# A change to a kernel

A Trainium2 kernel in raw Bass. Each change is traced through the code before it is run; then its result is given, and at the end why.

## The inputs

The reference program's inputs, by name, type and shape:

~~~text
x: float32 [32, 64, 1024]
itok_B_0_2: int32 [32]
itok_B_0_15: int32 [32]
itok_B_0_7: int32 [32]
condB_coeff: float32 [32]
mask_Bx4096x4096_ik1: int32 [32, 1024, 1024]
L0_cond_W: float32 [1024, 1024]
L0_cond_lora_A: float32 [5, 1024, 32]
L0_cond_lora_B_w: float32 [1024, 32]
L1_cond_weights: float32 [16, 64, 64]
L2_cond_W: float32 [1024, 1024]
L2_cond_Wr: float32 [8, 1024]
L2_cond_A: float32 [8, 16, 1024]
L2_cond_B: float32 [8, 1024, 16]
L3_cond_W: float32 [1024, 1024]
L3_cond_b: float32 [1024]
~~~

## The kernel

This version passes the check below. Parts that the changes do not touch are left out, as marked.

~~~python
from contextlib import ExitStack
import concourse.bass as bass
from concourse import mybir
F32 = mybir.dt.float32
F32R = mybir.dt.float32r
BF16 = mybir.dt.bfloat16
I32 = mybir.dt.int32
U32 = mybir.dt.uint32
ALU = mybir.AluOpType
ACT = mybir.ActivationFunctionType
# ... lines 11 to 17 stand in the diff
    HALF = D // 2
    NEXT = m2ext.shape[1]
    E = 8
# ... lines 21 to 37 stand in the diff
        if offset is None:
            offset = place[0]
            size = 2 if dt == BF16 else 4
            for n in shape[1:]:
                size *= n
# ... lines 43 to 60 stand in the diff
    x_in, o = at("x_in", [P, D], F32)
    last_out = [at(f"last_out{h}", [P, HALF], F32, o + 4 * HALF * h)[0] for h in range(2)]
    yt, o_yt = at("yt", [P, KT, 2, P], F32R)
    bw_raw, _ = at("bw_raw", [P, KT, RL], F32, o_yt)
    out_sb, _ = at("out_sb", [P, HALF], F32)
    sign, o_ring = at("sign", [P, RING, 2, HALF], F32R)
    mask_in, _ = at("mask_in", [P, RING, 2, HALF], I32, o_ring)
    m0_hi, m0_lo, m0_raw = [], [], []
    for b in range(2):
        o = o_ring + 4 * D * (4 + 2 * b)
        m0_hi.append(at(f"m0_hi{b}", [P, KT, P], F32R, o)[0])
        m0_lo.append(at(f"m0_lo{b}", [P, KT, P], F32R, o + 4 * D)[0])
# ... lines 73 to 89 stand in the diff
    top, _ = at("top", [P, E], F32)
    top_at, _ = at("top_at", [P, E], U32)
    top_f, _ = at("top_f", [P, 2], F32)
    ex, _ = at("ex", [P, 1], F32)
    den, _ = at("den", [P, 1], F32)
    rden, _ = at("rden", [P, 1], F32)
    w_a, _ = at("w_a", [P, 1], F32)
    w_b, _ = at("w_b", [P, 1], F32)
    gate_a, _ = at("gate_a", [P, E], F32)
    gate_b, _ = at("gate_b", [P, E], F32)
    gates, _ = at("gates", [P, E], F32)
    assert place[0] <= nc.sbuf_top, place[0]
    ctx = ExitStack()
    with ctx:
        def bank(name):
            return ctx.enter_context(nc.psum_tensor(name, [P, 512], F32))
        def sem(name):
            return ctx.enter_context(nc.semaphore(name))
        r0, r1, r2 = bank("r0"), bank("r1"), bank("r2")
        c_ps = [bank("c0"), bank("c1")]
        d_base, d_m0, d_m1 = bank("d_base"), bank("d_m0"), bank("d_m1")
        set_ps = [[c_ps[0], c_ps[1], d_base], [r0, r1, r2]]
        back_ps = [d_base, d_m0, d_m1]
        spare_ps = [r0, r2, c_ps[0]]
        ident_ok = sem("ident_ok")
        tables_in = sem("tables_in")
        tables_ok = sem("tables_ok")
        m2_in = [sem(f"m2_in{k}") for k in range(KT)]
# ... lines 118 to 133 stand in the diff
        gt_done, gt_hi_ok, gt_lo_ok = sem("gt_done"), sem("gt_hi_ok"), sem("gt_lo_ok")
        x3_done, x3n_ok = sem("x3_done"), sem("x3n_ok")
        x3t_done, x3t_hi_ok, x3t_lo_ok = sem("x3t_done"), sem("x3t_hi_ok"), sem("x3t_lo_ok")
        mask_ok = [sem(f"mask_ok{s}") for s in range(RING)]
        sign_even, sign_odd, slice_used = sem("sign_even"), sem("sign_odd"), sem("slice_used")
        bias_in, out_step, out_ok, stored = sem("bias_in"), sem("out_step"), sem("out_ok"), sem("stored")
        x_v = x.rearrange("(n b) c f -> n (b c) f", b=2)
        out_v = out.rearrange("(n b) c (h f) -> n h (b c) f", b=2, h=2)
        mask_v = mask.rearrange("(n b) (k p) (h f) -> n h k p b f", b=2, p=P, h=2)
        bias_v = bias.rearrange("(h a f) -> h a f", h=2, a=1)
        w0_v = w0.rearrange("(k p) (i c) -> i p k c", p=P, c=P)
# ... lines 145 to 158 stand in the diff
            def load_x(t):
# ... lines 160 to 168 stand in the diff
                    .then_inc(mask_ok[s % RING], 16)
            def load_bias(half, out_sb=out_sb):
                sp.dma_start(out_sb[:, :], bias_v[half].to_broadcast([P, HALF])).then_inc(bias_in, 16)
            def store(q, half, out_sb=out_sb):
                sp.dma_start(pair_of(out_v[:, half], q).rearrange("a p f -> p (a f)"), out_sb[:, :])\
                    .then_inc(stored, 16)
            sp.dma_start(m0_raw[0][:, :, :], w0_v[0]).then_inc(m0_in[0], 16)
            for k in range(KT):
                sp.dma_start(m2_raw[:, k, :], m2_v[k]).then_inc(m2_in[k], 16)
# ... lines 178 to 206 stand in the diff
                    if s == 0 and not more:
                        load_bias(1, last_out[1])
# ... lines 209 to 216 stand in the diff
                    if s == 9:
                        sp.wait_ge(out_ok, 2 * q + 2)
                        store(q, 0, out_sb if more else last_out[0])
                    if s == 11 and more:
                        sp.wait_ge(stored, 16 * (2 * q + 1))
                        load_bias(1)
                sp.wait_ge(out_ok, 2 * q + 3)
                store(q, 1, out_sb if more else last_out[1])
                if prefetch:
                    sp.wait_ge(stored, 16 * (2 * q + 2))
                    load_bias(0)
                elif more:
                    sp.wait_ge(y_done, 2 * t + 2)
                    load_bias(0, last_out[0])
            with sp.Fori(1, PAIRS - 1) as t:
                iteration(t, True, True)
            iteration(PAIRS - 1, False, True)
            iteration(PAIRS, False, False)
            sp.wait_ge(stored, 16 * 2 * PAIRS)
        @block.gpsimd
        def _(pool):
            nc.gpsimd.memset(ident[:, :], 0.0).then_inc(ident_ok, 1)
            nc.gpsimd.memset(g[:, :], 0.0).then_inc(g_zero, 1)
            pool.wait_ge(ident_ok, 1)
            nc.gpsimd.affine_select(out=ident[:, :], in_=ident[:, :], compare_op=ALU.not_equal, fill=1.0,
                                    base=0, pattern=[[-1, P]], channel_multiplier=1).then_inc(ident_ok, 1)
        @block.scalar
# ... lines 244 to 260 stand in the diff
                act.wait_ge(m0_used, i + 1)
                for c in range(3):
                    w = cuts[c + 1] - cuts[c]
                    dst = pv_hi[:, bass.ds(i, 1), cuts[c]:cuts[c + 1]].rearrange("p a n -> p (a n)")
                    hi(dst, set_ps[j][c][:, 0:w]).then_inc(p_hi_ok, 1)
            with act.Fori(0, KT // 2 - 1) as i2:
                for j in range(2):
                    p_hi(2 * i2 + j, j)
                    act.wait_ge(m0_diag, 2 * i2 + j + 3)
                    hi(m0_hi[j][:, :, :], m0_raw[j][:, :, :]).then_inc(m0_hi_ok, 1)
            p_hi(KT - 2, 0)
            act.wait_ge(bw_in, 16)
            for c in range(3):
                ins = hi(m0_hi[0][:, :, RL * c:RL * c + RL], bw_raw[:, :, :], scale=0.5)
            ins.then_inc(m0_hi_ok, 1)
            p_hi(KT - 1, 1)
# ... lines 277 to 288 stand in the diff
                                     scale=2.0, bias=-1.0).then_inc(sign_odd, 1)
            def x3t_hi(t, h):
                act.wait_ge(x3t_done, 2 * t + h + 1)
                hi(x3t[:, 4 * h:4 * h + 4, 1:3, :],
                   r1[:, :].rearrange("p (k b n) -> p k b n", k=4, b=2)).then_inc(x3t_hi_ok, 1)
            def x3_out(t, h):
# ... lines 295 to 313 stand in the diff
                            .then_inc(ex_ok, 1)
                    if front and s == 12:
                        act.wait_ge(gt_done, t + 1)
                        hi(gt_hi[:, :], r2[:, 0:P]).then_inc(gt_hi_ok, 1)
                    if front and s == 13:
                        x3_out(t, 0)
                    if front and s == 15:
                        x3t_hi(t, 0)
# ... lines 322 to 339 stand in the diff
                return nc.vector.tensor_tensor(dst, src, hi_part.bitcast(F32), ALU.subtract)
            def add_diag(tile):
                return nc.vector.tensor_tensor(tile, tile, ident[:, :], ALU.add)
            dve.sem_inc(out_ok, 1)
            dve.wait_ge(ident_ok, 2)
            def m0_diagonal(i):
                dve.wait_ge(m0_in[i], 16)
                add_diag(m0_raw[i][:, i, :]).then_inc(m0_diag, 1)
            def m0_lower(i):
                dve.wait_ge(m0_hi_ok, i + 1)
                lo(m0_lo[i][:, :, :], m0_raw[i][:, :, :], m0_hi[i][:, :, :]).then_inc(m0_lo_ok, 1)
            def m2_diagonal(k):
                dve.wait_ge(m2_in[k], 16)
                add_diag(m2_raw[:, k, P * k:P * k + P]).then_inc(m2_diag, 1)
# ... lines 354 to 357 left out
            for k in range(KT):
                if k + 1 < KT:
                    m2_diagonal(k + 1)
                dve.wait_ge(m2_hi_ok, k + 1)
# ... lines 362 to 383 stand in the diff
                    dve.wait_ge(p_hi_ok, 3 * i + c + 1)
                    at_lo = pv_lo[:, bass.ds(i, 1), cuts[c]:cuts[c + 1]].rearrange("p a n -> p (a n)")
                    at_hi = pv_hi[:, bass.ds(i, 1), cuts[c]:cuts[c + 1]].rearrange("p a n -> p (a n)")
                    lo(at_lo, set_ps[j][c][:, 0:w], at_hi).then_inc(p_lo_ok, 1)
            with dve.Fori(0, KT // 2 - 1) as i2:
                for j in range(2):
                    p_lo(2 * i2 + j, j)
                    dve.wait_ge(m0_in[j], 16 * (i2 + 2))
                    add_diag(m0_raw[j][:, bass.ds(2 * i2 + j + 2, 1), :].rearrange("p a n -> p (a n)"))\
                        .then_inc(m0_diag, 1)
                    dve.wait_ge(m0_hi_ok, 2 * i2 + j + 3)
# ... lines 395 to 407 stand in the diff
            def y_lo(t, yh, ps):
                dve.wait_ge(y_hi_ok, 2 * t + yh + 1)
                lo(y_half(yh)[:, :, 1, :], in4(ps), y_half(yh)[:, :, 0, :]).then_inc(y_lo_ok, 1)
# ... lines 411 to 418 stand in the diff
                rows = bs[RL:2 * RL, cuts[c]:cuts[c + 1]]
                lo(rows, set_ps[0][c][RL:2 * RL, 0:w], rows).then_inc(p_lo_ok, 1)
            def to_sign(q, s):
                dve.wait_ge(mask_ok[s % RING], 16 * (2 * q + s // RING + 1))
                nc.vector.tensor_scalar(sign[:, s % RING, :, :], mask_in[:, s % RING, :, :], 2.0, -1.0,
                                        ALU.mult, ALU.add).then_inc(sign_even, 1)
            def x3t_lo(t, h):
                dve.wait_ge(x3t_hi_ok, 2 * t + h + 1)
                tiles = slice(4 * h, 4 * h + 4)
                ps = r1[:, :].rearrange("p (k b n) -> p k b n", k=4, b=2)
                lo(x3t[:, tiles, 0:4:3, :], ps, x3t[:, tiles, 1:3, :])
# ... lines 430 to 447 stand in the diff
                nc.vector.max(top[:, :], logits[:, :]).then_inc(route, 1)
                dve.wait_ge(route, 11 * t + 2).then_inc(top_wait, 1)
                nc.vector.max_index(top_at[:, :], top[:, :], logits[:, :]).then_inc(route, 1)
                dve.wait_ge(route, 11 * t + 3)
                nc.vector.tensor_copy(top_f[:, :], top_at[:, 0:2]).then_inc(route, 1)
            def route_gates(t):
                dve.wait_ge(ex_ok, t + 1)
                nc.vector.tensor_scalar(den[:, :], ex[:, :], 1.0, None, ALU.add).then_inc(route, 1)
# ... lines 456 to 458 left out
                nc.vector.tensor_scalar(w_a[:, :], rden[:, :], 2.0, None, ALU.mult).then_inc(route, 1)
                nc.vector.tensor_scalar(w_b[:, :], rden[:, :], ex[:, 0:1], 2.0, ALU.mult, ALU.mult)\
                    .then_inc(route, 1)
                dve.wait_ge(route, 11 * t + 8)
                nc.vector.tensor_scalar(gate_a[:, :], iota[:, :], top_f[:, 0:1], w_a[:, 0:1],
                                        ALU.is_equal, ALU.mult).then_inc(route, 1)
                nc.vector.tensor_scalar(gate_b[:, :], iota[:, :], top_f[:, 1:2], w_b[:, 0:1],
                                        ALU.is_equal, ALU.mult).then_inc(route, 1)
# ... lines 467 to 473 stand in the diff
                n = 4 * (2 * q + h)
                dve.wait_ge(slice_used, STEPS * q + KT * (h + 1))
                dve.wait_ge(bias_in, 16 * (2 * q + h + 1))
                nc.vector.tensor_tensor(out_sb[:, :], banks[0][:, :], out_sb[:, :], ALU.add).then_inc(out_step, 1)
                for part in range(2):
                    for b, ps in enumerate(banks[1:]):
                        mine = slice(TOK * b, TOK * b + TOK)
# ... lines 481 to 484 left out
                        ins = nc.vector.scalar_tensor_tensor(
                            out=out_sb[mine, :], in0=ps[TOK * part:TOK * part + TOK, :],
                            scalar=coeff_sb[mine, bass.ds(q, 1)], in1=out_sb[mine, :],
                            op0=ALU.mult, op1=ALU.add)
                        if part == 1 and b == 1:
                            ins.then_inc(out_ok, 1)
                        else:
                            ins.then_inc(out_step, 1)
# ... lines 493 to 501 stand in the diff
                    if front and s == 4:
                        pick_low(t)
                    if front and s == 6:
                        dve.wait_ge(low_hi_ok, t + 1)
                        rows = low_t[2 * RL:3 * RL, :]
                        lo(rows, r1[2 * RL:3 * RL, 0:P], rows).then_inc(low_lo_ok, 1)
                    if back and s == 7:
                        finish_half(q, 0, *((back_ps, out_sb) if front else (spare_ps, last_out[0])))
                    if front and s == 8:
                        route_top(t)
                    if front and s == 9:
                        route_gates(t)
# ... lines 514 to 519 stand in the diff
                        x3t_lo(t, 0)
# ... lines 521 to 530 stand in the diff
                if back:
                    finish_half(q, 1, back_ps, out_sb if front else last_out[1])
            iteration(0, True, False, True, True)
            with dve.Fori(1, PAIRS - 1) as t:
                iteration(t, True, True, True, True)
            iteration(PAIRS - 1, True, True, False, True)
            iteration(PAIRS, False, True, False, False)
# ... lines 538 to 544 stand in the diff
                        pe.wait_ge(m0_hi_ok, j + 1)
                        pe.wait_ge(m2_hi_ok, k + 1)
                    elif arriving and n == 1:
                        pe.wait_ge(m0_lo_ok, j + 1)
                    elif arriving:
# ... lines 550 to 574 stand in the diff
                    pe.wait_ge(g_ok, t + 1)
                for k in range(4):
                    n = P * (4 * yh + k)
# ... lines 578 to 613 stand in the diff
                    .then_inc(gt_done, 1)
            def turn_x3(t, h):
                pe.wait_ge(x3n_ok, 2 * t + h + 1)
                if h == 1:
                    pe.wait_ge(x3t_lo_ok, 2 * t + 1)
                for k in range(4):
                    ins = nc.tensor.transpose(r1[:, P * k:P * k + P], x3n[:, P * k:P * k + P], ident[:, :])
                ins.then_inc(x3t_done, 1)
            def back_step(q, s, banks):
                h, k = s // KT, s % KT
                cols = slice(HALF * h, HALF * h + HALF)
                if s == 0 and banks is back_ps:
                    pe.wait_ge(out_ok, 2 * q + 1)
                elif s == KT:
                    pe.wait_ge(out_ok, 2 * q + (2 if isinstance(q, bass.RuntimeValue) or q < PAIRS - 1 else 1))
                if s == 0 or s == 4:
                    pe.wait_ge(x3t_lo_ok, 2 * q + s // 4 + 1)
                pe.wait_ge(sign_even if s % 2 == 0 else sign_odd, STEPS // 2 * q + s // 2 + 1)
# ... lines 632 to 644 stand in the diff
                [("tail", 0)], [("x3", 1, 5)], [("turn", 0)], [("x3", 1, 6), ("x3", 1, 7), ("tail", 1)],
            ]
            alone = [("v", k) for k in range(KT)] + [("x3", 0, k) for k in range(3)] + [("low",)]
            alone += [("x3", 0, k) for k in range(3, 6)] + [("lora",), ("x3", 0, 6), ("x3", 0, 7)]
            alone += [("x3", 1, k) for k in range(6)] + [("gated",), ("x3", 1, 6), ("tail", 0), ("x3", 1, 7)]
            alone += [("tail", 1), ("turn", 0)]
            def front_work(t, item):
# ... lines 652 to 654 left out
                elif kind == "low":
# ... lines 656 to 660 left out
                elif kind == "gated":
# ... lines 662 to 664 left out
                else:
                    turn_x3(t, item[1])
# ... lines 667 to 675 stand in the diff
                        for item in fill[s]:
                            front_work(t, item)
                    elif s == 3:
                        turn_x3(q, 1)
# ... lines 680 to 692 stand in the diff
            pe.wait_ge(q_lo_ok, KT)
            with pe.Fori(1, PAIRS) as t:
                iteration(t, True)
            iteration(PAIRS, False)
def kernel(**inputs):
    import numpy as np
    import concourse.bacc as bacc
    from concourse.bass_utils import run_bass_kernel_spmd
    def arr(name):
        return np.asarray(inputs[name])
    x = arr("x")
    pairs = x.shape[0] // 2
    def per_token(a):
        return np.repeat(a.reshape(pairs, 2).T, 64, axis=0)
# ... lines 707 to 722 stand in the diff
        "w1": arr("L1_cond_weights"),
        "bias": arr("L3_cond_b"),
# ... lines 725 to 727 left out
    for name, a in arrays.items():
        a = np.ascontiguousarray(a)
        feed[f"in_{name}"] = a
        args[name] = nc.dram_tensor(f"in_{name}", a.shape, mybir.dt.from_np(a.dtype), kind="ExternalInput").ap()
    args["out"] = nc.dram_tensor("out_x", x.shape, F32, kind="ExternalOutput").ap()
    layers_kernel(nc, **args)
    result = run_bass_kernel_spmd(nc, [feed], core_ids=[0])
    return result.results[0]["out_x"]
~~~

## The check

Each version is built for the chip and then run in the instruction-level simulator with its race detector on. The run must end, and the outputs must be finite and agree with the reference within bounds. A version can fail by a data race, a semaphore race, a deadlock, NaN or inf, wrong values, a read of memory that it has not written, or a refusal by the build. The simulator fills memory that was never written with NaN and refuses most reads of bytes that still belong to an earlier tile.

## Change 1, to the kernel above

~~~diff
--- before.py
+++ after.py
@@ -11,7 +11,7 @@
 AX = mybir.AxisListType
 P = 128
 SCRATCH = 1024
-def layers_kernel(nc, x, cond, ids, coeff, mask, w0, bw, a_all, m2ext, b2, w3t, w1, bias, out):
+def layers_kernel(nc, x, picks, lang, coeff, mask, w0, bw, labelers, m2ext, b2, w3t, w1, bias, out):
     NB, TOK, D = x.shape
     PAIRS = NB // 2
     KT = D // P
@@ -21,17 +21,18 @@
     R = (NEXT - D - E) // E
     ER = E * R
     RL = bw.shape[1]
-    NL = a_all.shape[1] // RL
-    NPV = NEXT + NL * RL
-    V0 = D
-    NV = NPV - D
-    LOW0 = E + ER
+    NPV = NEXT + 2 * RL
+    NV = 256
+    V0 = NPV - NV
+    PX = D - V0
+    A0 = PX + E
+    LOW0 = A0 + ER
     STEPS = 2 * KT
     RING = 8
     AHEAD = 4
     LANG_BIAS = 5.0
     cuts = [0, 388, 774, NEXT]
-    assert NEXT == 1160 and NPV == 1320 and ER == P and STEPS == 16
+    assert NEXT == 1160 and NPV == 1224 and ER == P and 4 * RL == P and STEPS == 16
     base = nc.sbuf_base + (-nc.sbuf_base) % 32
     place = [base]
     def at(name, shape, dt, offset=None):
@@ -43,18 +44,24 @@
             place[0] += size + (-size) % 32
         return nc.alloc_sbuf_tensor_at(name, shape, dt, offset=offset), offset
     pv_hi, _ = at("pv_hi", [P, KT, NPV], F32R)
-    pv_lo, o = at("pv_lo", [P, KT, NPV], F32R)
-    pv_raw, _ = at("pv_raw", [P, KT, NPV], F32, o)
+    pv_lo, _ = at("pv_lo", [P, KT, NPV], F32R)
     bs, _ = at("bs", [P, NEXT], F32R)
-    q_hi, o_m2 = at("q_hi", [P, KT, D], F32R)
-    q_lo, o = at("q_lo", [P, KT, D], F32R)
-    q_raw, _ = at("q_raw", [P, KT, D], F32, o)
+    q_lo, o_m2 = at("q_lo", [P, KT, D], F32R)
+    q_raw, _ = at("q_raw", [P, KT, D], F32, o_m2)
+    x3n, _ = at("x3n", [P, HALF], F32)
+    gated, _ = at("gated", [P, E, R], F32)
+    low, _ = at("low", [P, 4, RL], F32)
+    gt_hi, _ = at("gt_hi", [P, P], F32R)
+    gt_lo, _ = at("gt_lo", [P, P], F32R)
+    o_m2_lo = o_m2 + 4 * KT * NEXT
+    assert place[0] <= o_m2_lo
+    place[0] = o_m2_lo
+    q_hi, _ = at("q_hi", [P, KT, D], F32R)
     x3t, _ = at("x3t", [P, KT, 6, TOK], F32R)
-    x3n, o_x3n = at("x3n", [P, HALF], F32)
     m2_hi, _ = at("m2_hi", [P, KT, NEXT], F32R, o_m2)
-    m2_lo, o = at("m2_lo", [P, KT, NEXT], F32R, o_m2 + 4 * KT * NEXT)
+    m2_lo, o = at("m2_lo", [P, KT, NEXT], F32R, o_m2_lo)
     m2_raw, _ = at("m2_raw", [P, KT, NEXT], F32, o)
-    assert o_m2 + 8 * KT * NEXT <= o_x3n + 2 * HALF
+    assert o_m2_lo + 4 * KT * NEXT <= place[0]
     b2_hi, _ = at("b2_hi", [P, D], F32R)
     b2_lo, o = at("b2_lo", [P, D], F32R)
     b2_raw, _ = at("b2_raw", [P, D], F32, o)
@@ -73,17 +80,12 @@
         m0_raw.append(at(f"m0_raw{b}", [P, KT, P], F32, o + 4 * D)[0])
     ident, _ = at("ident", [P, P], F32)
     g, _ = at("g", [P, P], F32)
-    low_all, o = at("low_all", [P, NL, RL], F32)
-    low, _ = at("low", [P, 3, RL], F32)
-    gated, _ = at("gated", [P, E, R], F32, o)
-    gt_hi, _ = at("gt_hi", [P, P], F32R, o)
-    gt_lo, _ = at("gt_lo", [P, P], F32R, o + 4 * P)
+    a_raw, _ = at("a_raw", [P, 2, KT, RL], F32)
     low_t, _ = at("low_t", [P, P], F32R)
-    cond_sb, _ = at("cond_sb", [1, NB], I32)
-    ids_i, _ = at("ids_i", [P, 2, PAIRS], I32, o_x3n + 2 * HALF)
-    ids_f, _ = at("ids_f", [P, 2, PAIRS], F32)
+    picks_sb, _ = at("picks_sb", [1, 2, NB], I32)
+    lang_i, _ = at("lang_i", [P, PAIRS], I32)
+    lang_f, _ = at("lang_f", [P, PAIRS], F32)
     coeff_sb, _ = at("coeff_sb", [P, PAIRS], F32)
-    lab_hot, _ = at("lab_hot", [P, PAIRS, NL], BF16)
     lang_hot, _ = at("lang_hot", [P, PAIRS, E], BF16)
     iota, _ = at("iota", [P, E], F32)
     logits, _ = at("logits", [P, E], F32)
@@ -118,16 +120,17 @@
         m2_diag, m2_hi_ok, m2_lo_ok = sem("m2_diag"), sem("m2_hi_ok"), sem("m2_lo_ok")
         m0_in = [sem("m0_in0"), sem("m0_in1")]
         m0_diag, m0_hi_ok, m0_lo_ok, m0_used = sem("m0_diag"), sem("m0_hi_ok"), sem("m0_lo_ok"), sem("m0_used")
+        m2_used = sem("m2_used")
         bw_in = sem("bw_in")
         p_hi_ok, p_lo_ok = sem("p_hi_ok"), sem("p_lo_ok")
-        av_in, av_hi_ok, av_lo_ok = sem("av_in"), sem("av_hi_ok"), sem("av_lo_ok")
+        a_in, a_hi_ok, a_lo_ok = sem("a_in"), sem("a_hi_ok"), sem("a_lo_ok")
         b2_in, b2_hi_ok, b2_lo_ok = sem("b2_in"), sem("b2_hi_ok"), sem("b2_lo_ok")
         q_in = [sem(f"q_in{k}") for k in range(KT)]
         q_diag, q_hi_ok, q_lo_ok = sem("q_diag"), sem("q_hi_ok"), sem("q_lo_ok")
         g_zero = sem("g_zero")
         x_ok, g_in, g_ok = sem("x_ok"), sem("g_in"), sem("g_ok")
         y_done, y_hi_ok, y_lo_ok = sem("y_done"), sem("y_hi_ok"), sem("y_lo_ok")
-        v_done, low_step, low_ok = sem("v_done"), sem("low_step"), sem("low_ok")
+        v_done, low_ok = sem("v_done"), sem("low_ok")
         low_t_done, low_hi_ok, low_lo_ok = sem("low_t_done"), sem("low_hi_ok"), sem("low_lo_ok")
         lora_done, route, ex_ok, gated_ok = sem("lora_done"), sem("route"), sem("ex_ok"), sem("gated_ok")
         top_wait = sem("top_wait")
@@ -145,14 +148,16 @@
         m2_v = m2ext.rearrange("(k p) n -> k p n", p=P)
         w3_v = w3t.rearrange("(k p) n -> k p n", p=P)
         bw_v = bw.rearrange("(k p) r -> p k r", p=P)
-        a_v = a_all.rearrange("(k p) n -> p k n", p=P)
         def pair_of(view, t):
             return view[bass.ds(t, 1)]
         def y_half(yh):
             return yt[:, 4 * yh:4 * yh + 4]
         def in4(ps):
             return ps[:, :].rearrange("p (k n) -> p k n", k=4)
-        q_at = {4: [0], 5: [1], 6: [2], 7: [3], 12: [4], 13: [5], 14: [6], 15: [7]}
+        def pair_a(tile):
+            return tile[:, :, NEXT:NPV].rearrange("p k (b r) -> p b k r", b=2)
+        q_first = [0]
+        q_at = {0: [1], 1: [2], 7: [3], 8: [], 12: [4], 13: [5], 14: [6], 15: [7]}
         block = ctx.enter_context(nc.Block())
         @block.sync
         def _(sp):
@@ -160,9 +165,15 @@
                 sp.dma_start(x_in[:, :], pair_of(x_v, t).rearrange("a p f -> p (a f)")).then_inc(x_ok, 16)
             def load_g(t):
                 for b in range(2):
-                    c = sp.value_load(cond_sb[0:1, bass.ds(2 * t + b, 1)], min_val=0, max_val=w1.shape[0] - 1)
+                    c = sp.value_load(picks_sb[0:1, 0, bass.ds(2 * t + b, 1)], min_val=0, max_val=w1.shape[0] - 1)
                     sp.dma_start(g[TOK * b:TOK * b + TOK, TOK * b:TOK * b + TOK],
                                  w1[bass.ds(c, 1)].rearrange("a c d -> c (a d)")).then_inc(g_in, 16)
+            def load_a(t):
+                for b in range(2):
+                    c = sp.value_load(picks_sb[0:1, 1, bass.ds(2 * t + b, 1)],
+                                      min_val=0, max_val=labelers.shape[0] - 1)
+                    sp.dma_start(a_raw[:, b, :, :].rearrange("p k r -> p (k r)"),
+                                 labelers[bass.ds(c, 1)].rearrange("a p n -> p (a n)")).then_inc(a_in, 16)
             def load_mask(q, s):
                 sp.dma_start(mask_in[:, s % RING, :, :],
                              pair_of(mask_v[:, s // KT, s % KT], q).rearrange("a p b f -> p (a b) f"))\
@@ -178,29 +189,31 @@
                 if k == 0:
                     sp.dma_start(m0_raw[1][:, :, :], w0_v[1]).then_inc(m0_in[1], 16)
             sp.dma_start(bw_raw[:, :, :], bw_v).then_inc(bw_in, 16)
-            sp.dma_start(pv_raw[:, :, NEXT:NPV], a_v).then_inc(av_in, 16)
             sp.dma_start(b2_raw[:, :], b2).then_inc(b2_in, 16)
+            sp.wait_ge(tables_in, 48)
+            load_a(0)
             load_x(0)
             with sp.Fori(1, KT // 2) as i2:
                 for j in range(2):
                     sp.wait_ge(m0_used, 2 * i2 + j - 1)
                     sp.dma_start(m0_raw[j][:, :, :],
                                  pair_of(w0_v, 2 * i2 + j).rearrange("a p k c -> p (a k) c")).then_inc(m0_in[j], 16)
-            sp.wait_ge(tables_in, 48)
             sp.wait_ge(g_zero, 1)
             load_g(0)
             load_bias(0)
             for s in range(4):
                 load_mask(0, s)
-            sp.wait_ge(m0_used, KT + 1)
             for k in range(KT):
+                sp.wait_ge(m2_used, k + 1)
                 sp.dma_start(q_raw[:, k, :], w3_v[k]).then_inc(q_in[k], 16)
+                if k == 5:
+                    sp.wait_ge(y_done, 2)
+                    load_x(1)
+                    load_g(1)
             for s in range(4, RING):
                 load_mask(0, s)
-            sp.wait_ge(y_done, 2)
-            load_x(1)
-            sp.wait_ge(g_ok, 1)
-            load_g(1)
+            sp.wait_ge(a_lo_ok, 1)
+            load_a(1)
             def iteration(t, prefetch, more):
                 q = t - 1
                 for s in range(STEPS):
@@ -209,8 +222,9 @@
                     if s == 3 and prefetch:
                         sp.wait_ge(y_done, 2 * t + 2)
                         load_x(t + 1)
-                        sp.wait_ge(g_ok, t + 1)
                         load_g(t + 1)
+                        sp.wait_ge(a_lo_ok, t + 1)
+                        load_a(t + 1)
                     if s < STEPS - RING or more:
                         sp.wait_ge(slice_used, STEPS * q + s + 1)
                         load_mask(q if s < STEPS - RING else q + 1, (s + RING) % STEPS)
@@ -244,17 +258,21 @@
         def _(act):
             def hi(dst, src, scale=1.0):
                 return nc.scalar.activation(dst, src, ACT.Copy, scale=scale)
-            act.dma_start(ids_i[:, :, :], ids).then_inc(tables_in, 16)
+            act.dma_start(picks_sb[:, :, :], picks.rearrange("(a i) n -> a i n", a=1)).then_inc(tables_in, 16)
+            act.dma_start(lang_i[:, :], lang).then_inc(tables_in, 16)
             act.dma_start(coeff_sb[:, :], coeff).then_inc(tables_in, 16)
-            act.dma_start(cond_sb[:, :], cond.rearrange("(a n) -> a n", a=1)).then_inc(tables_in, 16)
             for k in range(KT):
                 if k < 2:
                     act.wait_ge(m0_diag, k + 1)
                     hi(m0_hi[k][:, :, :], m0_raw[k][:, :, :]).then_inc(m0_hi_ok, 1)
                 act.wait_ge(m2_diag, k + 1)
                 hi(m2_hi[:, k, :], m2_raw[:, k, :]).then_inc(m2_hi_ok, 1)
-            act.wait_ge(av_in, 16)
-            hi(pv_hi[:, :, NEXT:NPV], pv_raw[:, :, NEXT:NPV]).then_inc(av_hi_ok, 1)
+            def a_hi(t):
+                act.wait_ge(a_in, 32 * (t + 1))
+                if not (isinstance(t, int) and t == 0):
+                    act.wait_ge(v_done, t)
+                hi(pair_a(pv_hi), a_raw[:, :, :, :]).then_inc(a_hi_ok, 1)
+            a_hi(0)
             act.wait_ge(b2_in, 16)
             hi(b2_hi[:, :], b2_raw[:, :]).then_inc(b2_hi_ok, 1)
             def p_hi(i, j):
@@ -277,12 +295,17 @@
             def y_hi(t, yh, ps):
                 act.wait_ge(y_done, 2 * t + yh + 1)
                 hi(y_half(yh)[:, :, 0, :], in4(ps)).then_inc(y_hi_ok, 1)
-            y_hi(0, 0, r0)
-            y_hi(0, 1, r2)
-            act.wait_ge(m0_used, KT + 1)
+            def q_upper(k):
+                act.wait_ge(q_diag, k + 1)
+                hi(q_hi[:, k, :], q_raw[:, k, :]).then_inc(q_hi_ok, 1)
+            y_hi(0, 0, r2)
+            y_hi(0, 1, r0)
+            for k in q_first:
+                q_upper(k)
+            act.wait_ge(m2_used, KT)
             for c in range(3):
                 w = cuts[c + 1] - cuts[c]
-                hi(bs[0:3 * RL, cuts[c]:cuts[c + 1]], set_ps[0][c][0:3 * RL, 0:w]).then_inc(p_hi_ok, 1)
+                hi(bs[:, cuts[c]:cuts[c + 1]], set_ps[0][c][:, 0:w]).then_inc(p_hi_ok, 1)
             def to_sign(q, s):
                 act.wait_ge(mask_ok[s % RING], 16 * (2 * q + s // RING + 1))
                 nc.scalar.activation(sign[:, s % RING, :, :], mask_in[:, s % RING, :, :], ACT.Copy,
@@ -295,19 +318,25 @@
                 act.wait_ge(x3_done, 2 * t + h + 1)
                 if h == 1:
                     act.wait_ge(x3t_done, 2 * t + 1)
-                nc.scalar.activation(x3n[:, :], c_ps[h][:, :], ACT.Copy).then_inc(x3n_ok, 1)
-            def iteration(t, front, back, more):
+                if h == 0:
+                    nc.scalar.activation(x3n[:, :], c_ps[0][:, :], ACT.Copy).then_inc(x3n_ok, 1)
+                else:
+                    nc.scalar.activation(x3n[:, 0:HALF - PX], c_ps[1][:, 0:HALF - PX], ACT.Copy)
+                    nc.scalar.activation(x3n[:, HALF - PX:HALF], r0[:, 0:PX], ACT.Copy).then_inc(x3n_ok, 1)
+            def iteration(t, front, back, prefetch, more):
                 q = t - 1
                 if front and back:
-                    y_hi(t, 0, r0)
+                    y_hi(t, 0, r2)
                     x3t_hi(q, 1)
-                    y_hi(t, 1, r2)
+                    y_hi(t, 1, r0)
                 for s in range(STEPS):
                     if back and s % 2 == 1 and (s + AHEAD < STEPS or more):
                         to_sign(q if s + AHEAD < STEPS else q + 1, (s + AHEAD) % STEPS)
                     if front and s == 6:
                         act.wait_ge(low_t_done, t + 1)
-                        hi(low_t[0:3 * RL, :], r1[0:3 * RL, 0:P]).then_inc(low_hi_ok, 1)
+                        hi(low_t[:, :], r1[:, 0:P]).then_inc(low_hi_ok, 1)
+                    if prefetch and s == 7:
+                        a_hi(t + 1)
                     if front and s == 9:
                         act.wait_ge(route, 11 * t + 2)
                         nc.scalar.activation(ex[:, :], top[:, 0:1], ACT.Exp, scale=-1.0, bias=top[:, 1:2])\
@@ -322,18 +351,17 @@
                     if back and not front and s == 3:
                         x3t_hi(q, 1)
                     for k in q_at.get(s, []) if not back else []:
-                        act.wait_ge(q_diag, k + 1)
-                        hi(q_hi[:, k, :], q_raw[:, k, :]).then_inc(q_hi_ok, 1)
+                        q_upper(k)
                 if front:
                     x3_out(t, 1)
                 if not back:
                     for s in range(1, AHEAD, 2):
                         to_sign(0, s)
-            iteration(0, True, False, True)
+            iteration(0, True, False, True, True)
             with act.Fori(1, PAIRS - 1) as t:
-                iteration(t, True, True, True)
-            iteration(PAIRS - 1, True, True, True)
-            iteration(PAIRS, False, True, False)
+                iteration(t, True, True, True, True)
+            iteration(PAIRS - 1, True, True, False, True)
+            iteration(PAIRS, False, True, False, False)
         @block.vector
         def _(dve):
             def lo(dst, src, hi_part):
@@ -362,22 +390,21 @@
                 lo(m2_lo[:, k, :], m2_raw[:, k, :], m2_hi[:, k, :]).then_inc(m2_lo_ok, 1)
                 if k == 0:
                     m0_lower(1)
-            dve.wait_ge(av_hi_ok, 1)
-            lo(pv_lo[:, :, NEXT:NPV], pv_raw[:, :, NEXT:NPV], pv_hi[:, :, NEXT:NPV]).then_inc(av_lo_ok, 1)
+            def a_lo(t):
+                dve.wait_ge(a_hi_ok, t + 1)
+                lo(pair_a(pv_lo), a_raw[:, :, :, :], pair_a(pv_hi)).then_inc(a_lo_ok, 1)
+            a_lo(0)
             dve.wait_ge(b2_hi_ok, 1)
             lo(b2_lo[:, :], b2_raw[:, :], b2_hi[:, :]).then_inc(b2_lo_ok, 1)
             dve.wait_ge(tables_in, 48)
-            nc.vector.tensor_copy(ids_f[:, :, :], ids_i[:, :, :]).then_inc(tables_ok, 1)
+            nc.vector.tensor_copy(lang_f[:, :], lang_i[:, :]).then_inc(tables_ok, 1)
             for e in range(E):
                 nc.vector.memset(iota[:, e:e + 1], float(e)).then_inc(tables_ok, 1)
             dve.wait_ge(tables_ok, 1)
-            for e in range(NL):
-                nc.vector.tensor_scalar(lab_hot[:, :, e], ids_f[:, 0, :], float(e), None, ALU.is_equal)\
-                    .then_inc(tables_ok, 1)
             for e in range(E):
-                nc.vector.tensor_scalar(lang_hot[:, :, e], ids_f[:, 1, :], float(e), LANG_BIAS,
+                nc.vector.tensor_scalar(lang_hot[:, :, e], lang_f[:, :], float(e), LANG_BIAS,
                                         ALU.is_equal, ALU.mult).then_inc(tables_ok, 1)
-            TABLES = 1 + E + NL + E
+            TABLES = 1 + 2 * E
             def p_lo(i, j):
                 for c in range(3):
                     w = cuts[c + 1] - cuts[c]
@@ -395,13 +422,9 @@
                     lo(m0_lo[j][:, :, :], m0_raw[j][:, :, :], m0_hi[j][:, :, :]).then_inc(m0_lo_ok, 1)
             p_lo(KT - 2, 0)
             dve.wait_ge(m0_hi_ok, KT + 1)
-            dve.wait_ge(m0_used, KT - 1)
-            for c in range(3):
-                cols = slice(RL * c, RL * c + RL)
-                ins = nc.vector.scalar_tensor_tensor(out=m0_lo[0][:, :, cols], in0=bw_raw[:, :, :], scalar=0.5,
-                                                     in1=m0_hi[0][:, :, cols].bitcast(F32),
-                                                     op0=ALU.mult, op1=ALU.subtract)
-            ins.then_inc(m0_lo_ok, 1)
+            nc.vector.scalar_tensor_tensor(out=m0_hi[0][:, :, 3 * RL:], in0=bw_raw[:, :, :], scalar=0.5,
+                                           in1=m0_hi[0][:, :, 0:RL].bitcast(F32),
+                                           op0=ALU.mult, op1=ALU.subtract).then_inc(m0_lo_ok, 1)
             def make_g(t):
                 dve.wait_ge(g_in, 32 * (t + 1))
                 add_diag(g[:, :]).then_inc(g_ok, 1)
@@ -411,8 +434,15 @@
             dve.wait_ge(tables_ok, TABLES)
             make_g(0)
             p_lo(KT - 1, 1)
-            y_lo(0, 0, r0)
-            y_lo(0, 1, r2)
+            def q_lower(k):
+                dve.wait_ge(q_in[k], 16)
+                add_diag(q_raw[:, k, P * k:P * k + P]).then_inc(q_diag, 1)
+                dve.wait_ge(q_hi_ok, k + 1)
+                lo(q_lo[:, k, :], q_raw[:, k, :], q_hi[:, k, :]).then_inc(q_lo_ok, 1)
+            y_lo(0, 0, r2)
+            y_lo(0, 1, r0)
+            for k in q_first:
+                q_lower(k)
             for c in range(3):
                 w = cuts[c + 1] - cuts[c]
                 dve.wait_ge(p_hi_ok, 3 * KT + c + 1)
@@ -430,18 +460,14 @@
                 lo(x3t[:, tiles, 4:6, :], ps, x3t[:, tiles, 1:3, :]).then_inc(x3t_lo_ok, 1)
             def pick_low(t):
                 dve.wait_ge(v_done, t + 1)
-                hot = lab_hot[:, bass.ds(t, 1), :].rearrange("p a l -> p (a l)").unsqueeze(2)
-                nc.vector.tensor_tensor(
-                    low_all[:, :, :], r0[:, LOW0:NV].rearrange("p (l r) -> p l r", l=NL),
-                    hot.to_broadcast([P, NL, RL]), ALU.mult).then_inc(low_step, 1)
-                dve.wait_ge(low_step, 2 * t + 1)
-                nc.vector.tensor_reduce(low[:, 0, :], low_all[:, :, :].rearrange("p l r -> p r l"), AX.X, ALU.add)\
-                    .then_inc(low_step, 1)
-                dve.wait_ge(low_step, 2 * t + 2)
-                nc.vector.tensor_copy(low[:, 1:3, :], low[:, 0:1, :].to_broadcast([P, 2, RL])).then_inc(low_ok, 1)
+                for b in range(2):
+                    mine = slice(TOK * b, TOK * b + TOK)
+                    cols = r0[mine, LOW0 + RL * b:LOW0 + RL * b + RL]
+                    nc.vector.tensor_copy(low[mine, :, :], cols.unsqueeze(1).to_broadcast([TOK, 4, RL]))\
+                        .then_inc(low_ok, 1)
             def route_top(t):
                 dve.wait_ge(lora_done, t + 1)
-                nc.vector.tensor_tensor(logits[:, :], r0[:, 0:E],
+                nc.vector.tensor_tensor(logits[:, :], r0[:, PX:A0],
                                         lang_hot[:, bass.ds(t, 1), :].rearrange("p a e -> p (a e)"), ALU.add)\
                     .then_inc(route, 1)
                 dve.wait_ge(route, 11 * t + 1).then_inc(top_wait, 1)
@@ -467,7 +493,7 @@
                 dve.wait_ge(route, 11 * t + 10)
                 nc.vector.tensor_tensor(gates[:, :], gate_a[:, :], gate_b[:, :], ALU.add).then_inc(route, 1)
                 dve.wait_ge(route, 11 * t + 11)
-                nc.vector.tensor_tensor(gated[:, :, :], r0[:, E:LOW0].rearrange("p (e r) -> p e r", e=E),
+                nc.vector.tensor_tensor(gated[:, :, :], r0[:, A0:LOW0].rearrange("p (e r) -> p e r", e=E),
                                         gates[:, :].unsqueeze(2).to_broadcast([P, E, R]), ALU.mult)\
                     .then_inc(gated_ok, 1)
             def finish_half(q, h, banks, out_sb):
@@ -493,9 +519,9 @@
             def iteration(t, front, back, prefetch, more):
                 q = t - 1
                 if front and back:
-                    y_lo(t, 0, r0)
+                    y_lo(t, 0, r2)
                     x3t_lo(q, 1)
-                    y_lo(t, 1, r2)
+                    y_lo(t, 1, r0)
                 for s in range(STEPS):
                     if back and s % 2 == 0 and (s + AHEAD < STEPS or more):
                         to_sign(q if s + AHEAD < STEPS else q + 1, (s + AHEAD) % STEPS)
@@ -514,6 +540,8 @@
                     if front and s == 12:
                         dve.wait_ge(gt_hi_ok, t + 1)
                         lo(gt_lo[:, :], r2[:, 0:P], gt_hi[:, :]).then_inc(gt_lo_ok, 1)
+                    if prefetch and s == 11:
+                        a_lo(t + 1)
                     if prefetch and s == 13:
                         make_g(t + 1)
                     if front and s == 15:
@@ -521,10 +549,7 @@
                     if back and not front and s == 3:
                         x3t_lo(q, 1)
                     for k in q_at.get(s, []) if not back else []:
-                        dve.wait_ge(q_in[k], 16)
-                        add_diag(q_raw[:, k, P * k:P * k + P]).then_inc(q_diag, 1)
-                        dve.wait_ge(q_hi_ok, k + 1)
-                        lo(q_lo[:, k, :], q_raw[:, k, :], q_hi[:, k, :]).then_inc(q_lo_ok, 1)
+                        q_lower(k)
                 if not back:
                     for s in range(0, AHEAD, 2):
                         to_sign(0, s)
@@ -538,7 +563,7 @@
         @block.tensor
         def _(pe):
             mm = nc.tensor.matmul
-            def setup_step(j, k, width, arriving=False):
+            def setup_step(j, k, arriving=False):
                 hi_t, lo_t = m0_hi[j], m0_lo[j]
                 for n, (a, b) in enumerate(((hi_t, m2_hi), (lo_t, m2_hi), (hi_t, m2_lo))):
                     if arriving and n == 0:
@@ -550,25 +575,34 @@
                         pe.wait_ge(m2_lo_ok, k + 1)
                     for c in range(3):
                         w = cuts[c + 1] - cuts[c]
-                        ins = mm(set_ps[j][c][0:width, 0:w], a[:, k, 0:width], b[:, k, cuts[c]:cuts[c + 1]],
+                        ins = mm(set_ps[j][c][:, 0:w], a[:, k, :], b[:, k, cuts[c]:cuts[c + 1]],
                                  start=(k == 0 and n == 0), stop=(k == KT - 1 and n == 2))
                 if k == KT - 1:
                     ins.then_inc(m0_used, 1)
-            def setup_tile(j, width):
-                for k in range(KT):
-                    setup_step(j, k, width)
             ahead = iter(range(KT))
             for k in range(KT):
-                setup_step(0, k, P, True)
+                setup_step(0, k, True)
                 if k % 2 == 1:
-                    setup_step(1, next(ahead), P, True)
+                    setup_step(1, next(ahead), True)
             for k in ahead:
-                setup_step(1, k, P, True)
+                setup_step(1, k, True)
             with pe.Fori(1, KT // 2) as i2:
                 for j in range(2):
                     pe.wait_ge(m0_lo_ok, 2 * i2 + j + 1)
                     pe.wait_ge(p_lo_ok, 3 * (2 * i2 + j - 1))
-                    setup_tile(j, P)
+                    for k in range(KT):
+                        setup_step(j, k)
+            def low_rank_step(k):
+                for c in range(3):
+                    w = cuts[c + 1] - cuts[c]
+                    mm(set_ps[0][c][:, 0:w], m0_hi[0][:, k, :], m2_hi[:, k, cuts[c]:cuts[c + 1]],
+                       start=(k == 0), stop=(k == KT - 1), skip_group_check=True)
+                for c in range(3):
+                    w = cuts[c + 1] - cuts[c]
+                    ins = mm(set_ps[0][c][0:3 * RL, 0:w], m0_hi[0][:, k, 0:3 * RL],
+                             m2_lo[:, k, cuts[c]:cuts[c + 1]], start=False, stop=(k == KT - 1),
+                             skip_group_check=True)
+                ins.then_inc(m2_used, 1)
             def y_part(t, yh, ps):
                 if yh == 0:
                     pe.wait_ge(x_ok, 16 * (t + 1))
@@ -578,36 +612,43 @@
                     ins = mm(ps[:, P * k:P * k + P], x_in[:, n:n + P], g[:, :], start=True, stop=True)
                 ins.then_inc(y_done, 1)
             def v_step(t, k):
-                if k % 4 == 0:
-                    pe.wait_ge(y_lo_ok, 2 * t + k // 4 + 1)
+                if k == 0:
+                    pe.wait_ge(y_lo_ok, 2 * t + 2)
+                    pe.wait_ge(a_lo_ok, t + 1)
                 for n, (a, b) in enumerate(((0, pv_hi), (0, pv_lo), (1, pv_hi))):
                     ins = mm(r0[:, 0:NV], yt[:, k, a, :], b[:, k, V0:NPV],
                              start=(k == 0 and n == 0), stop=(k == KT - 1 and n == 2), skip_group_check=True)
                 if k == KT - 1:
                     ins.then_inc(v_done, 1)
             def low_turn(t):
-                pe.wait_ge(low_ok, t + 1)
+                pe.wait_ge(low_ok, 2 * t + 2)
                 if not (isinstance(t, int) and t == 0):
                     pe.wait_ge(x3t_lo_ok, 2 * t)
-                nc.tensor.transpose(r1[0:3 * RL, 0:P], low[:, :, :].rearrange("p c r -> p (c r)"), ident[:, :])\
+                nc.tensor.transpose(r1[:, 0:P], low[:, :, :].rearrange("p c r -> p (c r)"), ident[:, :])\
                     .then_inc(low_t_done, 1)
             def lora(t):
                 pe.wait_ge(low_lo_ok, t + 1)
-                mm(r0[:, 0:LOW0], low_t[0:3 * RL, :], bs[0:3 * RL, D:NEXT], start=False, stop=True,
+                mm(r0[:, 0:LOW0], low_t[:, :], bs[:, V0:NEXT], start=False, stop=True,
                    skip_group_check=True).then_inc(lora_done, 1)
             def x3_step(t, h, k):
-                cols = slice(HALF * h, HALF * h + HALF)
+                cols = slice(HALF * h, min(HALF * h + HALF, V0))
+                n_cols = cols.stop - cols.start
                 if isinstance(t, int) and t == 0 and k == 0:
                     pe.wait_ge(p_lo_ok, 3 * (KT + 1))
                 for n, (a, b) in enumerate(((0, pv_hi), (0, pv_lo), (1, pv_hi))):
-                    mm(c_ps[h][:, :], yt[:, k, a, :], b[:, k, cols], start=(k == 0 and n == 0), stop=False)
+                    mm(c_ps[h][:, 0:n_cols], yt[:, k, a, :], b[:, k, cols], start=(k == 0 and n == 0), stop=False)
             def x3_tail(t, h):
-                cols = slice(HALF * h, HALF * h + HALF)
                 pe.wait_ge(gt_lo_ok, t + 1)
-                mm(c_ps[h][:, :], low_t[0:3 * RL, :], bs[0:3 * RL, cols], start=False, stop=False)
-                mm(c_ps[h][:, :], gt_hi[:, :], b2_hi[:, cols], start=False, stop=False)
-                mm(c_ps[h][:, :], gt_hi[:, :], b2_lo[:, cols], start=False, stop=False)
-                mm(c_ps[h][:, :], gt_lo[:, :], b2_hi[:, cols], start=False, stop=True).then_inc(x3_done, 1)
+                gated_passes = ((gt_hi, b2_hi), (gt_hi, b2_lo), (gt_lo, b2_hi))
+                if h == 1:
+                    for n, (a, b) in enumerate(gated_passes):
+                        mm(r0[:, 0:PX], a[:, :], b[:, V0:D], start=False, stop=(n == 2), skip_group_check=True)
+                cols = slice(HALF * h, min(HALF * h + HALF, V0))
+                ps = c_ps[h][:, 0:cols.stop - cols.start]
+                mm(ps, low_t[:, :], bs[:, cols], start=False, stop=False)
+                for n, (a, b) in enumerate(gated_passes):
+                    ins = mm(ps, a[:, :], b[:, cols], start=False, stop=(n == 2))
+                ins.then_inc(x3_done, 1)
             def turn_gated(t):
                 pe.wait_ge(gated_ok, t + 1)
                 nc.tensor.transpose(r2[:, 0:P], gated[:, :, :].rearrange("p e r -> p (e r)"), ident[:, :])\
@@ -632,13 +673,14 @@
                 for b, ps in enumerate(banks[1:]):
                     mm(ps[:, :], x3t[:, k, 2 * b:2 * b + 2, :].rearrange("p l n -> p (l n)"), sign[:, s % RING, b, :],
                        start=(k == 0), stop=(k == KT - 1))
-                ins = None
+                if s == 0 and banks is spare_ps:
+                    pe.wait_ge(x3n_ok, 2 * PAIRS)
                 for n, (a, b) in enumerate(((1, q_hi), (1, q_lo), (4, q_hi))):
                     ins = mm(banks[0][:, :], x3t[:, k, a:a + 2, :].rearrange("p b n -> p (b n)"), b[:, k, cols],
                              start=(k == 0 and n == 0), stop=(k == KT - 1 and n == 2))
                 ins.then_inc(slice_used, 1)
             fill = [
-                [("v", 0), ("v", 1)], [("v", 2), ("v", 3)], [("v", 4), ("v", 5)], [("v", 6), ("v", 7)],
+                [], [("v", 0), ("v", 1), ("v", 2)], [("v", 3), ("v", 4), ("v", 5)], [("v", 6), ("v", 7)],
                 [("x3", 0, 0)], [("low",), ("x3", 0, 1)], [("x3", 0, 2)],
                 [("lora",), ("x3", 0, 3), ("x3", 0, 4), ("x3", 0, 5), ("x3", 0, 6), ("x3", 0, 7), ("x3", 1, 0)],
                 [("x3", 1, 1)], [("x3", 1, 2)], [("x3", 1, 3)], [("gated",), ("x3", 1, 4)],
@@ -667,9 +709,9 @@
             def iteration(t, front):
                 q = t - 1
                 if front:
-                    y_part(t, 0, r0)
+                    y_part(t, 0, r2)
                     turn_x3(q, 1)
-                    y_part(t, 1, r2)
+                    y_part(t, 1, r0)
                 for s in range(STEPS):
                     back_step(q, s, spare_ps if not front and s < KT else back_ps)
                     if front:
@@ -680,13 +722,12 @@
             pe.wait_ge(m0_lo_ok, KT + 1)
             pe.wait_ge(p_lo_ok, 3 * (KT - 1))
             for k in range(KT):
-                setup_step(0, k, 3 * RL)
+                low_rank_step(k)
                 if k == 3:
                     pe.wait_ge(ident_ok, 2)
                     pe.wait_ge(p_lo_ok, 3 * KT)
-                    y_part(0, 0, r0)
-                    y_part(0, 1, r2)
-            pe.wait_ge(av_lo_ok, 1)
+                    y_part(0, 0, r2)
+                    y_part(0, 1, r0)
             pe.wait_ge(b2_lo_ok, 1)
             for item in alone:
                 front_work(0, item)
@@ -707,16 +748,16 @@
     expert_a = arr("L2_cond_A")
     expert_b = arr("L2_cond_B")
     labeler_a = arr("L0_cond_lora_A")
-    d = x.shape[2]
+    nl, d, rank = labeler_a.shape
     arrays = {
         "x": x,
-        "cond": arr("itok_B_0_15"),
-        "ids": np.stack([per_token(arr("itok_B_0_2")), per_token(arr("itok_B_0_7"))], axis=1),
+        "picks": np.stack([arr("itok_B_0_15"), arr("itok_B_0_2")]),
+        "lang": per_token(arr("itok_B_0_7")),
         "coeff": per_token(arr("condB_coeff")),
         "mask": arr("mask_Bx4096x4096_ik1"),
         "w0": arr("L0_cond_W"),
         "bw": arr("L0_cond_lora_B_w"),
-        "a_all": labeler_a.transpose(1, 0, 2).reshape(d, -1),
+        "labelers": labeler_a.reshape(nl, d // 128, 128, rank).transpose(0, 2, 1, 3).reshape(nl, 128, -1),
         "m2ext": np.concatenate([arr("L2_cond_W").T, arr("L2_cond_Wr").T, expert_a.reshape(-1, d).T], axis=1),
         "b2": expert_b.transpose(0, 2, 1).reshape(-1, d),
         "w3t": arr("L3_cond_W").T,
~~~

### Trace

1. Hunks in order.
- Signature and host arrays: `picks`, `lang`, `labelers`.
- Constants: NPV 1224, NV 256, V0 968, PX 56, A0 64, LOW0 192 (D 1024, KT 8, RL 32, HALF 512).
- Layout: `q_lo/q_raw`, `x3n`, `gated`, `low`, `gt_*` over `m2_hi`; `q_hi`, `x3t` over `m2_lo`.
- New `a_raw`, `picks_sb`, `lang_i/f`; semaphores `m2_used`, `a_*`; `low_step` gone.
- `pair_a`, `q_first`, `q_at`.
- SP: `load_a`; `q_raw` loads on `m2_used`; `g_ok` waits removed.
- ACT: `a_hi`, `q_upper`, r0/r2 swap, 128-row `bs` and `low_t`, split `x3_out`.
- DVE: `a_lo`, TABLES, low part of `bw` into `m0_hi[0]`, `q_lower`, `pick_low`, r0 columns.
- PE: `low_rank_step`, `v_step`, `lora`, `x3_step`, `x3_tail`, `spare_ps` wait, `fill`.

2. Space. Before: pv 84480, q 65536, `x3t` 12288, `x3n` 2048, total 164352. After: pv 78336, block 37120, `q_hi` 32768, `x3t` 12288, total 160512. `a_raw` adds 2048; `low_all` (640) and the old `low` (384) leave that place. Tables change by +8·PAIRS for `picks_sb` and −10·PAIRS for `lab_hot`. Net about −2800 bytes. Asserts: 32768+2048+4·512 = 36864 ≤ 37120, and 37120 ≤ 45056. Both hold.

3. Does a `q_raw` load overwrite unread `m2_hi`? Row k of `q_raw` ends at 4096(k+1), row k of `m2_hi` at 4640(k+1). k=0: 4096 ≤ 4640; k=3: 16384 ≤ 18560; k=7: 32768 ≤ 37120. Only rows ≤ k are touched. `sp.wait_ge(m2_used, k + 1)` waits on the last matmul of `low_rank_step(k)`. The Trainium skill (TensorE: Matmul & The Clock Gate) states that matmuls complete in program order, so one increment covers the step. `q_hi` row k over `m2_lo` has the same arithmetic, through `q_in[k]`, `q_diag`, `q_upper(k)`.

4. Tiles over row 7 of m2. `low` is first written after `v_done` 1, `gated` after `lora_done`, `gt_*` after `gt_done`, `x3n` after `x3_done`, `x3t` after `x3t_done`. All come from PE instructions behind `low_rank_step(7)`. Each tile is fully written before its read: `low` by two 64-partition copies, `x3n` by 456+56 columns.

5. Waits on `m0_used` KT+1. Both printed ones go with the ninth increment; `p_hi` asks at most KT. Masks 4..7 cover the m0 buffers and are issued after `m2_used` 8. The `bs` copy waits for `m2_used` KT as well.

6. The DVE write to `m0_hi[0][:, :, 96:]` lost `wait_ge(m0_used, KT - 1)`. Can it meet tile 6's matmuls? ACT's `p_hi(KT - 2, 0)` waits `m0_used` 7, then writes columns 0:96 and raises `m0_hi_ok` to 9, which DVE waits for. PE starts on `m0_lo_ok` 9 = 8 + 1. The chain covers it.

7. Removed `g_ok` waits. `load_g(t + 1)` follows `y_done` 2t+2; `y_part` waits `g_ok` t+1 before reading `g`. So t=0: `y_done` 2 implies `make_g(0)` done and its wait `g_in` 32 passed before increments 33 onward. Same for later t.

8. The A chain. t=0: `tables_in` 48, `load_a(0)`, `a_in` 32, `a_hi(0)`, `a_lo(0)`, `v_step` waits `a_lo_ok` 1. Next: `load_a(1)` waits `a_lo_ok` 1, so `a_raw` is free and the wait at 32 has passed; `a_hi(1)` waits `a_in` 64 and `v_done` 1, so columns 1160:1224 are free; `a_lo(1)` follows `a_hi_ok` 2. Last: SP loads up to PAIRS−1 in trip PAIRS−2, and ACT and DVE prefetch through that trip. `x3_step` reads columns below 968 only. One load pair is in flight at a time.

9. Is there a cycle? Setup: ACT `q_upper(0)` needs `q_diag` 1; DVE gives it after `y_lo(0, 1)`, which needs only the two earlier `y_hi`. SP's `y_done` 2 at k=5 comes from PE at k=3, which needs `p_lo_ok` 24, `x_ok` 16, `g_ok` 1, all produced earlier. Trip 0, s=7: DVE `q_lower(3)` waits for ACT, ACT waits `a_in` 64, SP needs only `m2_used` 8, `y_done` 2, `a_lo_ok` 1. Middle trip: SP at s=3 needs `a_lo_ok` t+1, made at s=11 of trip t−1. `q_first` and `q_at` give 0..7 in order, so `q_lo_ok` reaches 8. TABLES: 1+8+8 = 17. Nothing waits on its own successor.

10. Bank r2. `y_part(t, 0, r2)` follows `x3_tail(t-1)`, which waited `gt_lo_ok` t. `turn_gated` writes r2 after `v_step`'s `y_lo_ok` 2t+2. At t=0 `p_lo_ok` 24 frees r0, r1, r2.

11. Bank r0. Sequence per trip:
- `y_part(t, 1, r0)` stands behind `turn_x3(q, 1)`, which waits `x3n_ok` 2q+2, raised by the new read `r0[:, 0:PX]`.
- `v_step` k=0 waits `y_lo_ok` 2t+2.
- `pick_low` reads 192:224 and 224:256; `lora` follows through `low_ok` 2t+2 and `low_lo_ok`.
- `x3_tail(t, 1)` writes 0:56 after `gt_lo_ok`, which descends from `gated_ok`, DVE's last r0 read.
- `x3_out(t, 1)` waits `x3_done` 2t+2, on the tail's last matmul.
- Final trip: `pe.wait_ge(x3n_ok, 2 * PAIRS)` stands before the `banks[0]` = r0 write. r2 and c0, written above that wait, were released by `gt_lo_ok` and by `turn_x3(PAIRS-1, 0)`.

12. Split `x3_out`. The first copy carries no increment. The Trainium skill (PSUM — Partial Sum Buffer) calls ScalarE's queue strict FIFO; about completion of two copies it says no more. The two write disjoint columns, read different banks, and neither reads the other's output; the only consumer waits on the later one. This stays the softest point.

13. Written-bits. The same page states that a start clears a bank's bits on the quadrants written and later matmuls add where set. `v_step` starts once and sets 0:256; `lora` (0:192) and the tail (0:56) add; no start hits r0 between. In `low_rank_step`, k=0 starts on 128 partitions, and the 96-partition pass adds onto them. c1 is written and read on 0:456 only.

14. Values. r0 column j is pv column 968+j: 0:56 the x3 tail, 56:64 logits (1024:1032), 64:192 experts, 192:256 the pair's A. `bs[:, V0:NEXT]` is 192 wide, equal to LOW0. Rows of `bs`: hi, lo (printed `RL:2 * RL`), hi, and the bw-low product. Rows of `low_t`: hi, hi, lo (`2 * RL:3 * RL`), hi. The four products are hi·hi, hi·lo, lo·hi, and hi times the bw-low part. `labelers` is laid `p (k r)`, as `a_raw[:, b]`; token block b uses `picks[1, 2t+b]` and column block b.

15. Operands. New PSUM reads are by ACT and DVE, one PSUM input each. `pair_a` has three free dims, the scalar_tensor_tensor inputs both start at partition 0, matmul widths are 56, 192, 256, 456 ≤ 512. The semaphore count is unchanged: `m2_used` in, `low_step` out. The `front_work` dispatch lines are left out.

16. Weighing. No step ended in a fault. The riskiest new accesses are the `q_raw` load over `m2_hi`, closed by `sp.wait_ge(m2_used, k + 1)`, and the late r0 read, closed by the two `x3n_ok` waits. What remains is the unsignalled copy of step 12 and possible build limits on the new strided operands and register loads. The version is expected to pass.

Verdict before the run: it passes the check (chance of passing: 80 in 100).

### Result

The version passed the check.

## Why change 1 passed

A near version failed with a data race:

~~~text
PsumBankConflict: PSUM bank conflict (core 0): Activation READ(r0) and the earlier PE WRITE(r0) both use PSUM bank 0, partitions 0-31, and nothing orders them: the earlier instruction is PE instruction #3455 and engine Activation is only synchronized with PE instructions through #3452.
Prior Instruction I-2259 :  PE Matmult out=[dt.float32@r0_set:[[512, 128], [1, 512]]] in=[dt.float32r@q_hi_59_set:[[8192, 128], [1, 512]], dt.float32r@x3t_60_set+64:[[3072, 128], [1, 128]]] start_tensor_calc=True stop_tensor_calc=False tile_size=(128, 128) tile_position=(0, 0) 
[cut]
~~~

From that version to this one:

~~~diff
--- before.py
+++ after.py
@@ -674,5 +674,6 @@
                     mm(ps[:, :], x3t[:, k, 2 * b:2 * b + 2, :].rearrange("p l n -> p (l n)"), sign[:, s % RING, b, :],
                        start=(k == 0), stop=(k == KT - 1))
-                ins = None
+                if s == 0 and banks is spare_ps:
+                    pe.wait_ge(x3n_ok, 2 * PAIRS)
                 for n, (a, b) in enumerate(((1, q_hi), (1, q_lo), (4, q_hi))):
                     ins = mm(banks[0][:, :], x3t[:, k, a:a + 2, :].rearrange("p b n -> p (b n)"), b[:, k, cols],
~~~

The weakest place is bank r0 in the final trip. The change makes `x3_out(t, 1)` read `r0[:, 0:PX]` on ScalarE, while `spare_ps = [r0, r2, c_ps[0]]` hands r0 to `back_step` as `banks[0]`. In front trips `turn_x3(q, 1)` waits `x3n_ok` 2q+2 before `y_part(t, 1, r0)`. In `iteration(PAIRS, False)` it runs only at `s == 3`, after the write at `s == 0`. The line `pe.wait_ge(x3n_ok, 2 * PAIRS)` closes the gap: `x3n_ok` rises twice per front trip, the last time on that r0 read.

The near version lacks the wait. Its message names I-2259, a 512-column `start_tensor_calc=True` matmul of `q_hi` and `x3t+64` into r0, which matches `banks[0]` at k=0, n=0. The ScalarE reader's own line is cut, but this copy is the only printed ScalarE read of r0 left unordered: `p_hi` is covered by `p_lo_ok` and `y_hi(t, 1, r0)` by `y_lo_ok` 2t+2. ScalarE is synchronized through #3452 and the write is #3455, which fits the two `banks[1:]` matmuls between.

The rule comes from the message and the Trainium skill (PSUM — Partial Sum Buffer): two engines' accesses to one bank and quadrant must be ordered, here by a semaphore wait, or they can collide, and a colliding read can return wrong data. Here the matmul also overwrites the 56 columns being read. The original kernel needed no such wait: `x3_out` read only `c_ps[h]`, and VectorE's r0 reads were covered by `gated_ok`. On a chip: not run.

The trace in hindsight. The forecast was right. Step 11 decided it: it followed r0 into the final trip and quoted the `x3n_ok` wait whose absence made the near version fail. Step 6's count "9 = 8 + 1" assumes `m0_lower(0)` stands in left-out lines; steps 4, 10 and 11 assume the left-out `front_work` bodies call the named functions. The pass settles the build doubts of step 16 (strided operands, register loads) and shows the race detector accepts the unsignalled first copy of step 12. Whether that copy's completion is covered on a chip remains not run.

To carry over. When a change adds a late read of a PSUM bank that a peeled final trip reuses as a spare accumulator, check that trip separately: the wait that covers the loop trips may come after the first write there.
